# A change to a kernel

A Trainium2 kernel in raw Bass. Each change is traced through the code before it is run; then its result is given, and at the end why.

## The inputs

From the reference program:

~~~python
kernel_name = 'mk_gnn_preln_d1_gnn_r64_127d04'
~~~

The reference program's inputs, by name, type and shape:

~~~text
x: float32 [100000, 128]
src: int32 [25000]
dst: int32 [25000]
edge_weight: float32 [25000]
L0_gnn_W1: float32 [128, 256]
L0_gnn_b1: float32 [256]
L0_gnn_Wrel2: float32 [256, 256]
L0_gnn_brel2: float32 [256]
L0_gnn_Wroot2: float32 [256, 256]
L0_gnn_Wrel3: float32 [256, 128]
L0_gnn_brel3: float32 [128]
L0_gnn_Wroot3: float32 [256, 128]
L0_gnn_g0: float32 [128]
L0_gnn_be0: float32 [128]
L0_gnn_g1: float32 [256]
L0_gnn_be1: float32 [256]
L0_gnn_g2: float32 [256]
L0_gnn_be2: float32 [256]
L0_gnn_g3: float32 [128]
L0_gnn_be3: float32 [128]
~~~

## The kernel

This version passes the check below. Parts that the changes do not touch are left out, as marked.

~~~python
from contextlib import ExitStack
import concourse.bass as bass
from concourse import mybir
FP = mybir.dt.float32
FR = mybir.dt.float32r
BF = mybir.dt.bfloat16
I32 = mybir.dt.int32
ALU = mybir.AluOpType
ACT = mybir.ActivationFunctionType
AXIS = mybir.AxisListType
P = 128
C = 128
TC = C + 2
G = 8
W = P * G
EG = 4
CW = P * EG
CH = W // CW
NS = 4
ES = 2
PS = 125
# ... lines 22 to 24 left out
TILES, CHUNKS = -(-NODES // W), -(-EDGES // CW)
MASK = -3.0e38
class Phase:
# ... lines 28 to 31 left out
    def sb(self, name, shape, dt=FP):
        return self.memory.enter_context(self.nc.sbuf_tensor(f"{self.name}_{name}", shape, dt))
    def pb(self, name, banks):
        return self.memory.enter_context(self.nc.psum_tensor(f"{self.name}_{name}", [128, banks, 512], FP))
# ... lines 36 to 39 left out
    def slots(self, name, n):
        return [self.sem(f"{name}{j}") for j in range(n)]
# ... lines 42 to 57 left out
def wait_use(eng, sem, i, per=1, upto=None, base=0):
    if isinstance(i, int) and i < 0:
        return
    eng.wait_ge(sem, i * per + (base + (per if upto is None else upto)))
def pipeline(eng, rounds, streams):
# ... lines 63 to 66 left out
    extra = max(-(-lag // slots) for slots, stages in streams for lag, _ in stages)
    def round_(i):
        for turn in range(most):
            for slots, stages in streams:
# ... lines 71 to 73 left out
                for lag, step in stages:
# ... lines 75 to 87 left out
def side_by_side(ph, rounds, works):
    block = ph.start()
    def run(eng, name):
        parts = [w[name](eng) for w in works if name in w]
        if parts:
            pipeline(eng, rounds, [(slots, stages) for slots, stages, _ in parts])
# ... lines 94 to 102 left out
    @block.scalar
    def _(act):
        run(act, "scalar")
    @block.tensor
    def _(pe):
        run(pe, "tensor")
    @block.vector
    def _(dve):
        run(dve, "vector")
def before(i, j, d, slots):
    return i - (d - j + slots - 1) // slots if d > j else i, (j - d) % slots
def build(nc, x, src, dst, ew, prm, out):
    N, E = x.shape[0], src.shape[0]
    NT, EC = TILES, CHUNKS
    NP, EP = NT * W, EC * CW
    DI = -(-NT // NS)
    ET, TS = EP // P, E // PS
    TB = -(-ET // 128)
    TR = ET // TB
    FULL = N // W * W
    PL = (N - FULL) // G
    LAST = E - (ET - 1) * P
    EI = DI
    assert (N, E) == (NODES, EDGES) and E == PS * TS and ET == TB * TR and FULL + PL * G == N and NT * ES == EC * NS
    H1 = prm["W1"].shape[1]
    BN = NT * CH + EC
    def dram(name, shape, dt=FP):
        return nc.dram_tensor(name, shape, dt, kind="Internal").ap()
    h0 = dram("h0_rows", (N + EP, TC))
    h1 = dram("h1_dense", (NT, C, 2, W))
    h2 = dram("h2_dense", (NT, C, 2, W))
    h3 = dram("h3_dense", (NT, C, 1, W))
# ... lines 135 to 141 stand in the diff
    r_rs = dram("row_rsqrt_deg_dst", (E,))
    r_neg_edge = dram("row_neg_edge", (EP,), BF)
    r_out = dram("row_out_node", (E,), I32)
    def tile_of(rows, k, tail=N):
        if isinstance(k, int) and k == NT - 1 and tail < NP:
            return rows[FULL:tail, :].rearrange("(p g) c -> p g c", g=G)
        return rows[0:NP if tail == NP else FULL, :].rearrange("(t p g) c -> t p g c", p=P, g=G)[k]
    def held(k):
        return PL if isinstance(k, int) and k == NT - 1 else P
    keep = ExitStack()
    with keep:
        def sb(name, shape, dt=FP):
            return keep.enter_context(nc.sbuf_tensor(name, shape, dt))
        ident = sb("ident", [128, 128])
        ones_row = sb("ones_row", [1, 128], BF)
        zero_row = sb("zero_row", [P, 2 * TC])
        w1 = sb("w1", [C, 1, H1])
        wroot = [None, None, None, sb("wroot3", [C, 2, C])]
        wrel = [None, None, sb("wrel2", [C, 2, H1]), sb("wrel3", [C, 2, C])]
        wfold = [None, None, sb("wroot2_fold", [C, 2, H1]), sb("wroot3_fold", [C, 2, C])]
        wparts = [sb(f"wroot2_{n}", [C, 2, H1], FR) for n in ("top", "rest")]
        bias = [None] + [sb(f"bias{n}", [C, k]) for n, k in ((1, 2), (2, 2), (3, 1))]
        bfold = [None] + [sb(f"bias{n}_fold", [C, k]) for n, k in ((1, 2), (2, 2), (3, 1))]
        gam = [sb(f"gamma{n}", [C, k]) for n, k in enumerate((1, 2, 2, 1))]
        bet = [sb(f"beta{n}", [C, k]) for n, k in enumerate((1, 2, 2, 1))]
        sca = [sb(f"bn_scale{n}", [C, k]) for n, k in enumerate((1, 2, 2, 1))]
        sft = [sb(f"bn_shift{n}", [C, k]) for n, k in enumerate((1, 2, 2, 1))]
        stats = sb("bn_stats_all", [C, 2, BN, 6])
        pos_c = sb("pos_cols", [P, ET], I32)
        out_c = sb("out_cols", [P, ET], I32)
        dst_c = sb("dst_cols", [P, ET], I32)
        inv_c = sb("inv_deg_src_cols", [P, ET])
# ... lines 174 to 181 left out
        def front_sb(name, shape, dt=FP):
            return front.enter_context(nc.sbuf_tensor(name, shape, dt))
        wroot[2], wfold[1] = front_sb("wroot2", [C, 2, H1]), front_sb("w1_fold", [C, 1, H1])
        mval = front_sb("map_values", [P, ET, 2])
        src_c = front_sb("src_cols", [P, ET], I32)
        ew_c = front_sb("weight_cols", [P, ET])
        gathered = {key: [keep.enter_context(nc.semaphore(f"sw_{key}{j}")) for j in range(n)]
                    for key, n in (("map", 1), ("rows", ES), ("x", ES), ("out", 1))}
        stood = [0] * ES
        STEPS, CONSTANTS = 27, 11
        with Phase(nc, "setup") as ph:
# ... lines 193 to 198 left out
            pos_i, pos_t = ph.sb("pos_i", [PS, TS], I32), ph.sb("pos_t", [P, ET], I32)
# ... lines 200 to 213 left out
            def rows_of(eng, to, row, done):
                eng.dma_start(to[:, 0, :], row[0:TR * P].rearrange("(t p) -> t p", p=P)).then_inc(done, 16)
                eng.dma_start(to[0:TR - 1, 1, :], row[TR * P:(ET - 1) * P].rearrange("(t p) -> t p", p=P)).then_inc(done, 16)
                eng.dma_start(to[TR - 1:TR, 1, 0:LAST], row[(ET - 1) * P:E].rearrange("(t p) -> t p", t=1)).then_inc(done, 16)
# ... lines 218 to 265 left out
            def _(pool):
# ... lines 267 to 275 left out
                pool.iota(pos_t[:, :], pattern=[[P, ET]], base=0, channel_multiplier=1).then_inc(cst, 1)
# ... lines 277 to 299 left out
            def _(dve):
# ... lines 301 to 308 left out
                link(dve.tensor_tensor_scan(pa[:, :], same[:, :], zeros[:, :], 1.0, ALU.mult, ALU.add))
                link(dve.tensor_tensor_scan(sc[:, :], same[:, :], w_b[:, :], 0.0, ALU.mult, ALU.add))
# ... lines 311 to 315 left out
                link(dve.tensor_tensor_scan(crow[:, 1:PS + 1], arow[:, :], brow[:, :], 0.0, ALU.mult, ALU.add))
                dve.wait_ge(ps_, 3)
                link(dve.tensor_copy(carry[:, :], pst3[0:PS, 0, 0:1]))
                dve.tensor_tensor_scan(dif[:, :], same[:, :], w_b[:, :], carry[:, 0:1], ALU.mult, ALU.add).then_inc(fill, 1)
                dve.wait_ge(fill, 3)
                link(dve.tensor_scalar(deg[:, :], dif[:, :], 1.0, None, ALU.add))
                link(dve.tensor_scalar(root[:, :].bitcast(I32), deg[:, :].bitcast(I32), 1, None, ALU.logical_shift_right))
                link(dve.tensor_scalar(root[:, :].bitcast(I32), root[:, :].bitcast(I32), -1, RSQRT_SEED, ALU.mult, ALU.add))
                for _ in range(3):
                    link(dve.scalar_tensor_tensor(halves[:, :], root[:, :], -0.5, deg[:, :], ALU.mult, ALU.mult))
                    link(dve.tensor_tensor(halves[:, :], halves[:, :], root[:, :], ALU.mult))
                    link(dve.scalar_tensor_tensor(root[:, :], halves[:, :], 1.5, root[:, :], ALU.add, ALU.mult))
# ... lines 328 to 330 left out
                link(dve.tensor_scalar(pos_n[:, :], pos_i[:, :], float(N), None, ALU.add))
                link(dve.tensor_tensor(dif[:, :], d_b[:, :], pos_n[:, :], ALU.subtract))
                link(dve.tensor_tensor(dif[:, :], dif[:, :], last[:, :], ALU.mult))
                link(dve.tensor_tensor(sidx[:, :], dif[:, :], pos_n[:, :], ALU.add))
                link(dve.tensor_scalar(neg[:, :], last[:, :], -MASK, MASK, ALU.mult, ALU.add))
                assert done[0] == STEPS
                dve.tensor_copy(mval[:, :, 0], pos_t[:, :])
                dve.tensor_reduce(last_sum[:, :], last[:, :], AXIS.X, ALU.add).then_inc(counted, 1)
# ... lines 339 to 341 left out
                dve.tensor_scalar(neg_share[:, :], pst[0:128, 0, 0:1], float(NP - N), -1.0 / N, ALU.add, ALU.mult).then_inc(counted, 1)
# ... lines 343 to 347 left out
                link(dve.tensor_reduce(count[:, 0, :], above[:, :, :], AXIS.X, ALU.add))
                link(dve.tensor_scalar(count[:, 1, :], count[:, 0, :], float(DI - 2), None, ALU.min))
                link(dve.tensor_copy(rounds_first[:, :, :], count[:, :, :]))
                for n, t in enumerate((src_c[:, :], dst_c[:, :], ew_c[:, :], out_c[:, :], mval[:, :, 1])):
# ... lines 352 to 355 left out
                    dve.tensor_copy(t, pst4[0:P, n, 0:ET])
# ... lines 357 to 359 left out
        def norm_rows(ph, stored):
            got, mom, nrm, hn = (ph.slots(f"ln_{n}", NS) for n in ("rows", "moments", "scales", "normalised"))
            step, summed = ph.slots("ln_step", NS), ph.slots("ln_summed", NS)
            preset, kept = ph.sem("ln_preset"), ph.sem("ln_kept")
            xt, ho = ph.sb("ln_x", [P, NS, G, C]), ph.sb("ln_ho", [P, NS, G, TC])
            bs = ph.sb("ln_bs", [P, NS, G, 6])
            sm, df, q, ve, nm, rs, nb = (ph.sb(f"ln_{n}", [P, NS, G]) for n in ("sum", "dif", "q", "ve", "nmean", "rstd", "nbias"))
            ps = ph.pb("ln_ps", 1)
            def sync(sp):
                def load(i, j):
                    wait_use(sp, hn[j], i - 1)
                    k = i * NS + j
                    sp.dma_start(xt[0:held(k), j, :, :], tile_of(x, k)).then_inc(got[j], 16)
# ... lines 373 to 380 left out
            def vector(dve):
                dve.memset(ho[:, :, :, C:C + 1], float(EP)).then_inc(preset, 1)
                dve.memset(ho[:, :, :, C + 1:TC], 1.0).then_inc(preset, 1)
                def moments_of(i, j, between=None):
                    wait_use(dve, got[j], i, 16)
                    for g in range(G):
                        ins = dve.bn_stats(bs[:, j, g, :], xt[:, j, g, :])
# ... lines 388 to 392 left out
                def pair_steps(a):
                    part = slice(a, a + 2)
                    bits = lambda t: t[:, part, :].bitcast(I32)
                    v, y, t = ve[:, part, :], rs[:, part, :], df[:, part, :]
                    todo = [
                        lambda: [dve.tensor_tensor(sm[:, part, :], bs[:, part, :, 1], bs[:, part, :, 4], ALU.add),
                                 dve.tensor_tensor(df[:, part, :], bs[:, part, :, 1], bs[:, part, :, 4], ALU.subtract),
                                 dve.tensor_tensor(q[:, part, :], bs[:, part, :, 2], bs[:, part, :, 5], ALU.add)],
                        lambda: [dve.tensor_scalar(nm[:, part, :], sm[:, part, :], -0.5, None, ALU.mult),
                                 dve.tensor_scalar(q[:, part, :], q[:, part, :], 1.0 / C, EPS, ALU.mult, ALU.add),
                                 dve.scalar_tensor_tensor(df[:, part, :], df[:, part, :], 0.25, df[:, part, :], ALU.mult, ALU.mult)],
                        lambda: [dve.tensor_tensor(ve[:, part, :], q[:, part, :], df[:, part, :], ALU.add)]]
                    todo += [lambda: [dve.tensor_scalar(bits(rs), bits(ve), 1, None, ALU.logical_shift_right)],
                             lambda: [dve.tensor_scalar(bits(rs), bits(rs), -1, RSQRT_SEED, ALU.mult, ALU.add)]]
                    todo += 3 * [lambda: [dve.scalar_tensor_tensor(t, y, -0.5, v, ALU.mult, ALU.mult)],
                                 lambda: [dve.tensor_tensor(t, t, y, ALU.mult)],
                                 lambda: [dve.scalar_tensor_tensor(y, t, 1.5, y, ALU.add, ALU.mult)]]
                    todo += [lambda: [dve.tensor_tensor(nb[:, part, :], nm[:, part, :], rs[:, part, :], ALU.mult)]]
# ... lines 411 to 439 left out
            def scalar(act):
                act.wait_ge(preset, 2)
                def normalise(i, j):
# ... lines 443 to 445 left out
                    for g in range(G):
                        ins = act.activation(ho[:, j, g, 0:C], xt[:, j, g, :], ACT.Relu, bias=nb[:, j, g:g + 1], scale=rs[:, j, g:g + 1])
                    ins.then_inc(hn[j], 1)
                return NS, [(2, normalise)], None
            def tensor(pe):
                def gram(i, j):
                    wait_use(pe, hn[j], i)
                    k = i * NS + j
                    rows = held(k)
                    first, final = isinstance(k, int) and k == 0, isinstance(k, int) and k == NT - 1
                    for g in range(G):
                        ins = pe.matmul(ps[:, 0, 0:TC], ho[0:rows, j, g, 0:C], ho[0:rows, j, g, :],
# ... lines 458 to 466 left out
        def map_scatter(ph, stored):
            gate, sem = ph.sem("ms_gate"), gathered["map"][0]
            def gpsimd(pool):
                def end():
                    for t in range(ET):
                        if t % (ES * EG) == 0:
                            gated(pool, stored, t // (ES * EG), 16)
                            pool.sem_inc(gate, 1)
                        rows = P if t < ET - 1 else LAST
                        pool.indirect_dma_start(h0[:, :], bass.IndirectOffsetOnAxis(ap=out_c[0:rows, t:t + 1], axis=0),
                                                mval[0:rows, t, :], None, element_offset=C).then_inc(sem, 16)
                    pool.wait_ge(sem, 16 * ET)
                return NS, [], end
            return dict(gpsimd=gpsimd)
        def dense_rows(ph, ps):
            got, flag, msk, tu, ev, mm, rl, st, sto = (ph.slots(f"dn_{n}", NS) for n in (
                "in", "flag", "masked", "turned", "column", "product", "relu", "stat", "stored"))
            gate = ph.sem("dn_gate")
# ... lines 485 to 487 left out
            def sync(sp):
                def load(i, j):
                    wait_use(sp, tu[j], i - 1, CH)
                    sp.dma_start(ht[:, j, :, :], tile_of(h0, i * NS + j, NP)).then_inc(got[j], 16)
# ... lines 492 to 498 left out
            def tensor(pe):
                def turn(i, j):
                    wait_use(pe, msk[j], i)
                    i1, j1 = before(i, j, 1, NS)
                    for c in range(CH):
                        wait_use(pe, ev[j1], i1, CH, c + 1)
                        for g in range(EG):
                            ins = pe.transpose(ps[:, c, g * P:(g + 1) * P], ht[:, j, c * EG + g, 0:C], ident[:, :])
# ... lines 507 to 540 left out
            def vector(dve):
                def mask(i, j):
                    wait_use(dve, got[j], i, 16)
# ... lines 544 to 546 left out
                def statistics(i, j):
                    for u in range(per):
                        m, c = divmod(u, CH)
                        wait_use(dve, rl[j], i, per, u + 1)
                        dve.sem_inc(gate, 1)
# ... lines 552 to 554 left out
        def edge_rows(ph, ps):
            names = "coefficients turned column spread message scan self z dst_product dst_relu dst_stat rows rows_out in_same in_mask used"
            co_s, tu, ev, spr, msg, scn, slf, zz, mm_d, rl_d, st_d, tr, ev_t, in_s, in_m, used = (ph.slots(f"ed_{x}", ES) for x in names.split())
            half, sto_d, sto_t, sto_h = (ph.slots(f"ed_{x}", ES) for x in ("half", "dst_stored", "rows_stored", "src_stored"))
            gate, gate_c, gate_d, gate_l, z0 = (ph.sem(f"ed_{x}") for x in ("gate", "gate_coefficients", "gate_stat", "gate_load", "zero_set"))
            gat = gathered["rows"]
            ts, td = ph.sb("ed_src_rows", [P, ES, EG, TC]), ph.sb("ed_dst_rows", [P, ES, EG, TC])
            co = ph.sb("ed_coef", [P, ES, 2, EG])
            xs, ms, se, xd = (ph.sb(f"ed_{n}", [C, ES, CW]) for n in ("src", "message", "sum", "dst"))
            ss, mk = ph.sb("ed_same", [C, ES, CW], BF), ph.sb("ed_mask", [1, ES, CW], BF)
            ho, tb = ph.sb("ed_ho", [C, ES, 2, CW]), ph.sb("ed_rows", [P, ES, EG, C])
            zero = ph.sb("ed_zero", [C, 1])
            tiles = tab[1][0:EP, :].rearrange("(k g p) c -> k p g c", p=P, g=EG)
            TURN, SPREAD, FIRST, SECOND = 4, 5, 6, 7
            HALVES = 2 * ES
            def chunk(step, part=None):
                def at(i, j):
                    if part is None:
                        step(i, j // 2, j % 2)
                    elif j % 2 == part:
                        step(i, j // 2)
                return at
            def gpsimd(pool):
                def end():
                    for k in range(EC):
# ... lines 580 to 582 left out
                        pool.sem_inc(gate, 1)
                        for to, idx in ((ts, src_c), (td, dst_c)):
                            for g in range(EG):
                                t = k * EG + g
                                pool.indirect_dma_start(to[:, j, g, :], None, h0[0:N, :],
                                                        bass.IndirectOffsetOnAxis(ap=idx[:, t:t + 1], axis=0)).then_inc(gat[j], 16)
                return ES, [], end
            def sync(sp):
                def load(i, j):
# ... lines 592 to 594 left out
                    sp.sem_inc(gate_l, 1)
# ... lines 596 to 601 left out
                def store_table(i, j):
                    k = i * ES + j
                    wait_use(sp, ev_t[j], i)
                    sp.dma_start(tiles[k], tb[:, j, :, :]).then_inc(sto_t[j], 16)
# ... lines 606 to 609 left out
                def end():
                    for j in range(ES):
                        for s in (sto_h, sto_t, sto_d):
                            sp.wait_ge(s[j], 16 * uses(ES, j))
                return HALVES, [(3, chunk(load, 0)), (5, chunk(store_src, 0)), (8, chunk(store_table, 0)), (8, chunk(store_dst, 1))], end
            def tensor(pe):
                def turn(i, j, part):
                    if part == 0:
                        wait_use(pe, gat[j], i, 16 * 2 * EG)
# ... lines 619 to 622 left out
                    for g in range(EG):
                        ins = pe.transpose(ps[:, TURN, g * P:(g + 1) * P], (ts, td)[part][:, j, g, 0:C], ident[:, :])
                    ins.then_inc(tu[j], 1)
                def spread(i, j, part):
                    if part == 0:
# ... lines 628 to 632 left out
                    for g in range(EG):
                        ins = pe.transpose(ps[:, SPREAD, g * P:(g + 1) * P], co[:, j, part, g:g + 1].broadcast_to([P, C]), ident[:, :])
                    ins.then_inc(spr[j], 1)
                def table(i, j):
# ... lines 637 to 639 left out
                    for g in range(EG):
# ... lines 641 to 655 left out
            def scalar(act):
                def columns(i, j, part):
                    wait_use(act, tu[j], i, 2, part + 1)
                    if part == 0:
# ... lines 660 to 663 left out
                    act.activation((xs, xd)[part][:, j, :], ps[:, TURN, 0:CW], ACT.Identity, bias=sft[0][:, 0:1],
                                   scale=sca[0][:, 0:1]).then_inc(ev[j], 1)
                def table_out(i, j):
                    wait_use(act, sto_t[j], i - 1, 16)
                    wait_use(act, tr[j], i)
                    act.activation(tb[:, j, :, :], ps[:, FIRST, 0:EG * C].rearrange("p (g c) -> p g c", g=EG), ACT.Copy).then_inc(ev_t[j], 1)
# ... lines 670 to 676 left out
            def vector(dve):
                dve.memset(zero[:, :], 0.0).then_inc(z0, 1)
                dve.wait_ge(z0, 1)
                def coefficients(i, j):
                    at = bass.ds((i * ES + j) * EG, EG)
                    wait_use(dve, gat[j], i, 16 * 2 * EG)
                    wait_use(dve, spr[j], i - 1, 2)
                    dve.sem_inc(gate_c, 1)
# ... lines 685 to 691 left out
                def sums(i, j):
# ... lines 693 to 703 left out
                    dve.tensor_tensor_scan(se[:, j, :], ss[:, j, :], ms[:, j, :], start, ALU.mult, ALU.add).then_inc(scn[j], 1)
                def self_loop(i, j):
# ... lines 706 to 710 left out
                    dve.tensor_tensor(xd[:, j, :], xd[:, j, :], se[:, j, :], ALU.add).then_inc(zz[j], 1)
                def statistics(i, j):
                    for m in range(2):
                        wait_use(dve, rl_d[j], i, 2, m + 1)
                        dve.sem_inc(gate_d, 1)
                        dve.bn_stats(stats[:, m, NT * CH + i * ES + j, :], ho[:, j, m, :]).then_inc(st_d[j], 1)
                return HALVES, [(2, chunk(coefficients, 0)), (5, chunk(sums, 0)), (5, chunk(self_loop, 1)), (8, chunk(statistics, 1))], None
            for j in range(ES):
                stood[j] += 16 * 2 * EG * uses(ES, j)
            return dict(sync=sync, gpsimd=gpsimd, tensor=tensor, vector=vector, scalar=scalar)
        def dense_layer(ph, n, kb, mb, h_in, h_out, ps):
# ... lines 722 to 724 left out
            got, mm, rl = ph.slots("dn_in", NS), ph.slots("dn_product", NS), ph.slots("dn_relu", NS)
            st, sto, gate = ph.slots("dn_stat", NS), ph.slots("dn_stored", NS), ph.sem("dn_gate")
# ... lines 727 to 733 left out
            def sync(sp):
                def load(i, j):
                    wait_use(sp, mm[j], i - 1, per)
                    k = i * NS + j
                    sp.dma_start(hi[:, j, :, :], h_in[k]).then_inc(got[j], 16)
# ... lines 739 to 745 left out
            def tensor(pe):
                def products(i, j):
                    wait_use(pe, got[j], i, 16)
# ... lines 749 to 778 left out
            def vector(dve):
                def statistics(i, j):
                    for u in range(per):
                        m, c = divmod(u, CH)
                        wait_use(dve, rl[j], i, per, u + 1)
                        dve.sem_inc(gate, 1)
                        dve.bn_stats(stats[:, m, (i * NS + j) * CH + c, :], ho[:, j, m, c * CW:(c + 1) * CW]).then_inc(st[j], 1)
                return NS, [(ahead + 1, statistics)], None
            def vector_split(dve):
                def parts(i, j):
                    wait_use(dve, got[j], i, 16)
# ... lines 790 to 796 left out
                        wait_use(dve, spl[j], i, 2 * kb * CH, 2 * u + 1)
                        dve.tensor_tensor(rest[:, j % 2, k, cc], x_u, top_u.bitcast(FP), ALU.subtract).then_inc(spl[j], 1)
                return NS, [(late, parts)], None
            work = dict(sync=sync, tensor=tensor, scalar=scalar, vector=vector)
            return (dict(vector=vector_split), work) if split else work
        def edge_layer(ph, n, ps, slots):
            kb, mb = 2, (2, 1)[n - 2]
            ks = n - 1
            l_turn, l_src, l_sum, l_rel, l_dst, l_out = {2: (1, 2, 3, 4, 5, 6), 3: (1, 1, 2, 2, 3, 4)}[n]
            base = list(stood)
            in_a, in_b, in_c = ph.slots("ed_in_a", slots), ph.slots("ed_in_b", slots), ph.slots("ed_in_c", slots)
            copied, gate, gate_d = ph.slots("ed_copied", slots), ph.sem("ed_gate"), ph.sem("ed_gate_d")
            gate_l = ph.sem("ed_gate_load")
            gat = gathered["rows"]
            sems = "turned z src_product src_relu src_stored affine message scan rel rel_out"
            tu, zz, mm_s, rl_s, sto_s, aff, msg, scn, mm_r, ev_r = (ph.slots(f"ed_{x}", slots) for x in sems.split())
            mm_d, rl_d, st_d, sto_d, tr, ev_t, sto_t = (ph.slots(f"ed_{x}", slots) for x in
                                                        "dst_product dst_relu dst_stat dst_stored rows rows_out rows_stored".split())
            ss = ph.sb("ed_same", [C, slots, CW], BF)
            cf = ph.sb("ed_coef", [C, slots, CW])
            xa = ph.sb("ed_xa", [C, slots, kb, CW])
            se = ph.sb("ed_sum", [C, slots, kb, CW])
            hd_in = ph.sb("ed_hd", [C, slots, kb, CW])
            mk = ph.sb("ed_mask", [1, slots, CW], BF)
            ho_d = ph.sb("ed_ho", [C, slots, mb, CW])
            hsi = ph.sb("ed_hs", [C, slots, max(ks, 1), CW])
            zero = ph.sb("ed_zero", [C, 1])
            z0 = ph.sem("ed_zero_set")
            tg = ph.sb("ed_gathered", [P, slots, EG, ks * C])
            ho_s = ph.sb("ed_ho_src", [C, slots, 2, CW])
            for j in range(slots):
                stood[j] += 16 * EG * uses(slots, j)
            if n == 2:
# ... lines 830 to 836 stand in the diff
            BS, BD, BT, BG = 3, 5, 7, 2
            def sync(sp):
                def load_source(i, j):
                    k = i * slots + j
                    wait_use(sp, mm_s[j], i - 1, 2)
                    sp.dma_start(hsi[:, j, :, :], hs[n - 2][k]).then_inc(in_a[j], 16)
                    if n == 2:
                        sp.dma_start(inv[:, j, :], line(r_isrc, k)).then_inc(in_a[j], 16)
                def load_rows(i, j):
                    k = i * slots + j
                    wait_use(sp, scn[j], i - 1, kb)
                    sp.sem_inc(gate_l, 1)
                    sp.dma_start(ss[:, j, :], line(r_same, k)).then_inc(in_b[j], 16)
                    sp.dma_start(cf[:, j, :], line(r_ew, k)).then_inc(in_b[j], 16)
                def load_dst(i, j):
                    k = i * slots + j
                    wait_use(sp, mm_d[j], i - 1, mb)
                    sp.dma_start(hd_in[:, j, :, :], hd[n - 1][k]).then_inc(in_c[j], 16)
                    sp.dma_start(mk[:, j, :], by_chunk(r_neg_edge)[k]).then_inc(in_c[j], 16)
                return slots, [(l_src, load_source), (l_sum, load_rows), (l_dst, load_dst)], None
            def gpsimd(pool):
                def end():
                    for k in range(EC):
                        i, j = divmod(k, slots)
                        wait_use(pool, tu[j], i - 1, ks)
                        pool.sem_inc(gate, 1)
                        for g in range(EG):
# ... lines 864 to 876 stand in the diff
                    wait_use(pe, gat[j], i, 16 * EG, base=base[j])
                    i1, j1 = before(i, j, 1, slots)
                    wait_use(pe, zz[j1], i1, 2)
                    for g in range(EG):
                        ins = pe.transpose(ps[:, BG, g * P:(g + 1) * P], tg[:, j, g, :], ident[0:P, 0:P])
                    ins.then_inc(tu[j], 1)
                def source(i, j):
                    i1, j1 = before(i, j, 1, slots)
                    if n == 2:
                        wait_use(pe, zz[j], i, 2)
                    else:
                        wait_use(pe, in_a[j], i, 16)
                        wait_use(pe, gat[j], i, 16 * EG, base=base[j])
                    for m in range(2):
                        wait_use(pe, rl_s[j1], i1, 2, m + 1)
                        o = ps[:, BS + m, 0:CW]
                        if n == 3:
                            for g in range(EG):
                                ins = pe.matmul(ps[:, BS + m, g * P:(g + 1) * P], tg[:, j, g, m * C:(m + 1) * C], ident[0:P, 0:P],
                                                start=g == 0, stop=False, is_transpose=True, skip_group_check=True)
                            ins.then_inc(tu[j], 1)
                        for k in range(ks):
                            w = w1 if n == 2 else wfold[2]
                            ins = pe.matmul(o, w[:, k, m * C:(m + 1) * C], hsi[:, j, k, :],
                                            start=n == 2 and k == 0, stop=k == ks - 1, skip_group_check=n == 3)
                        ins.then_inc(mm_s[j], 1)
                def rel(i, j):
                    i1, j1 = before(i, j, 1, slots)
                    for m in range(mb):
                        wait_use(pe, rl_d[j1], i1, mb, m + 1)
                        for k in range(kb):
                            wait_use(pe, scn[j], i, kb, k + 1)
# ... lines 909 to 944 left out
                stages = [(l_dst, table(0))] if n < 3 else []
                stages += [(l_dst, dst)]
                stages += [(l_dst, table(1))] if n == 2 else []
                stages += [(l_turn, turn)] if n == 2 else []
                stages += [(l_src, source)] if n > 1 else []
                stages += [(l_rel, rel)] if n == 2 else []
                return slots, stages, None
            def vector(dve):
                dve.memset(zero[:, :], 0.0).then_inc(z0, 1)
                dve.wait_ge(z0, 1)
                def source_z(i, j):
# ... lines 956 to 959 left out
                    dve.tensor_tensor(hsi[:, j, 0, :], hsi[:, j, 0, :], ps[:, BG, 0:CW], ALU.add).then_inc(zz[j], 1)
                def sums(i, j):
                    wait_use(dve, in_b[j], i, 32)
                    for k in range(kb):
                        wait_use(dve, aff[j], i, kb, k + 1)
                        dve.tensor_tensor(xa[:, j, k, :], xa[:, j, k, :], cf[:, j, :], ALU.mult).then_inc(msg[j], 1)
                    if n == 2:
                        wait_use(dve, mm_r[j], i - 1, mb)
                    else:
                        wait_use(dve, mm_d[j], i - 1, mb)
                    i1, j1 = before(i, j, 1, slots)
                    wait_use(dve, scn[j1], i1, kb)
                    for k in range(kb):
                        wait_use(dve, msg[j], i, kb, k + 1)
                        fresh = isinstance(i1, int) and i1 < 0
                        start = zero[:, 0:1] if fresh else se[:, j1, k, CW - 1:CW]
                        dve.tensor_tensor_scan(se[:, j, k, :], ss[:, j, :], xa[:, j, k, :], start, ALU.mult, ALU.add).then_inc(scn[j], 1)
                def statistics(i, j):
                    for m in range(mb):
                        wait_use(dve, rl_d[j], i, mb, m + 1)
                        dve.sem_inc(gate_d, 1)
                        dve.bn_stats(stats[:, m, NT * CH + i * slots + j, :], ho_d[:, j, m, :]).then_inc(st_d[j], 1)
                stages = [(l_dst, statistics)]
                stages += [(l_turn, source_z)] if n == 2 else []
                stages += [(l_sum, sums)]
                return slots, stages, None
            def scalar(act):
                def store_source(i, j):
                    wait_use(act, rl_s[j], i, 2)
                    act.dma_start(hs[1][i * slots + j], ho_s[:, j, :, :]).then_inc(sto_s[j], 16)
                def store_dst(i, j):
                    wait_use(act, rl_d[j], i, mb)
                    act.dma_start(hd[n][i * slots + j], ho_d[:, j, :, :]).then_inc(sto_d[j], 16)
# ... lines 993 to 1006 stand in the diff
                    if n == 2:
                        wait_use(act, sto_s[j], i - 1, 16)
                    for m in range(2):
                        wait_use(act, mm_s[j], i, 2, m + 1)
                        b = bias[1] if n == 2 else bfold[2]
                        act.activation(ho_s[:, j, m, :], ps[:, BS + m, 0:CW], ACT.Relu, bias=b[:, m:m + 1]).then_inc(rl_s[j], 1)
                def affine(i, j):
                    wait_use(act, scn[j], i - 1, kb)
                    for k in range(kb):
                        wait_use(act, rl_s[j], i, 2, k + 1)
                        act.activation(xa[:, j, k, :], ho_s[:, j, k, :], ACT.Identity, bias=sft[n - 1][:, k:k + 1],
                                       scale=sca[n - 1][:, k:k + 1]).then_inc(aff[j], 1)
                def rel_out(i, j):
                    wait_use(act, tr[j], i - 1, halves)
                    for m in range(2):
                        wait_use(act, mm_r[j], i, 2, m + 1)
                        act.activation(ag[:, j, m, :], ps[:, BD + m, 0:CW], ACT.Copy).then_inc(ev_r[j], 1)
                def table_out(half):
                    def rows_out(i, j):
                        if half == 0:
                            wait_use(act, sto_t[j], i - 1, 16)
                        wait_use(act, tr[j], i, halves, half + 1)
                        act.activation(tb[:, j, half * hg:(half + 1) * hg, :],
                                       ps[0:P, BT, 0:hg * kb * C].rearrange("p (g c) -> p g c", g=hg), ACT.Copy).then_inc(ev_t[j], 1)
                    return rows_out
                def dst_relu(i, j):
                    wait_use(act, sto_d[j], i - 1, 16)
                    wait_use(act, st_d[j], i - 1, mb)
                    b = bfold[n]
                    for m in range(mb):
                        wait_use(act, mm_d[j], i, mb, m + 1)
                        act.activation(ho_d[:, j, m, :], ps[:, BD + m, 0:CW], ACT.Relu, bias=b[:, m:m + 1]).then_inc(rl_d[j], 1)
                stages = [(l_dst, table_out(0))] if n < 3 else []
                stages += [(l_dst, dst_relu)]
                stages += [(l_dst, table_out(1))] if n == 2 else []
# ... lines 1042 to 1048 stand in the diff
            ratio = groups * CW / N
            steps_to_var = blocks + 10 if n else 7
            shared = n == 1 or n == 2
            with Phase(nc, f"fold{n}") as ph:
                s, pwd, pd = ph.sem("steps"), ph.sem("pow"), ph.sem("bias")
                mv = ph.sb("mv", [C, blocks, 2])
                t1, t2, t3 = (ph.sb(f"t{k}", [C, blocks]) for k in (1, 2, 3))
                ps = ph.pb("ps", 2)
                sq = ph.sb("sq", [C, blocks])
                v3 = ph.pb("v3", 2) if shared else None
                diag = ph.sb("diag", [C, C]) if n == 0 else None
                if n == 1:
                    inv_t, turned, inv_rows, inv_out = ph.pb("inv_t", 1), ph.sem("turned"), ph.sb("inv_rows", [TR, TB, P]), ph.sem("inv_out")
                    evicted = ph.sem("evicted")
                block = ph.start()
                @block.scalar
                def _(act):
                    if n == 1:
                        act.wait_ge(turned, TB)
                        for b in range(TB):
                            act.activation(inv_rows[:, b, :], inv_t[0:TR, 0, b * P:(b + 1) * P], ACT.Copy).then_inc(evicted, 1)
                        act.wait_ge(evicted, TB)
                        act.dma_start(r_isrc.rearrange("(b t p) -> t b p", b=TB, p=P), inv_rows[:, :, :]).then_inc(inv_out, 16)
                        act.wait_ge(inv_out, 16)
                @block.vector
                def _(dve):
                    done = [0]
                    def link(ins):
                        done[0] += 1
                        ins.then_inc(s, 1)
                        dve.wait_ge(s, done[0])
                    if n == 0:
                        link(dve.tensor_tensor(diag[:, :], moments[:, 0:C], ident[:, :], ALU.mult))
                        link(dve.tensor_reduce(t2[:, :], diag[:, :], AXIS.X, ALU.add))
# ... lines 1083 to 1085 left out
                    else:
                        for b in range(blocks):
                            dve.bn_aggr(mv[:, b, :], stats[:, b, 0:groups, :].rearrange("p g s -> p (g s)")).then_inc(s, 1)
# ... lines 1089 to 1092 left out
                        link(dve.tensor_tensor(t2[:, :], var, t1[:, :], ALU.add))
                        link(dve.tensor_scalar(t2[:, :], t2[:, :], ratio, None, ALU.mult))
                        link(dve.tensor_scalar(t1[:, :], mean, ratio, None, ALU.mult))
                    if n:
                        link(dve.scalar_tensor_tensor(t1[:, :], quiet[n][:, :], neg_share[:, 0:1], t1[:, :], ALU.mult, ALU.add))
                        link(dve.tensor_tensor(sq[:, :], quiet[n][:, :], quiet[n][:, :], ALU.mult))
                        link(dve.scalar_tensor_tensor(t2[:, :], sq[:, :], neg_share[:, 0:1], t2[:, :], ALU.mult, ALU.add))
# ... lines 1100 to 1103 left out
                    link(dve.tensor_scalar(t2[:, :], t2[:, :], 0.0, EPS, ALU.max, ALU.add))
# ... lines 1105 to 1117 left out
                    for m in range(b_in.shape[1]):
                        dve.wait_ge(pd, m + 1)
                        link(dve.tensor_tensor(b_out[:, m:m + 1], b_in[:, m:m + 1], ps[:, m, 0:1], ALU.add))
                    if n == 0:
                        link(dve.tensor_scalar(quiet[1][:, :], b_out[:, :], 0.0, None, ALU.max))
                    if shared:
                        nb = b_in.shape[1]
                        for m in range(nb):
                            dve.wait_ge(pd, nb + m + 1)
                            link(dve.scalar_tensor_tensor(quiet[n + 1][:, m:m + 1], v3[:, m, 0:1], b_out[:, m:m + 1], zeros_c[:, :], ALU.add, ALU.max))
                @block.gpsimd
                def _(pool):
                    pool.wait_ge(s, steps_to_var)
                    pool.tensor_tensor(t3[:, :], t2[:, :], mhalf[:, 0:blocks], ALU.pow).then_inc(pwd, 1)
                @block.tensor
                def _(pe):
                    if n == 1:
                        for b in range(TB):
                            pe.transpose(inv_t[0:TR, 0, b * P:(b + 1) * P], inv_c[:, b * TR:(b + 1) * TR], ident[:, :]).then_inc(turned, 1)
                    if weight is None:
                        return
                    pe.wait_ge(s, steps_to_var + 3)
                    for m in range(b_in.shape[1]):
                        for k in range(blocks):
                            ins = pe.matmul(ps[:, m, 0:1], weight[:, k, m * C:(m + 1) * C], sft[n][:, k:k + 1],
                                            start=k == 0, stop=k == blocks - 1)
                        ins.then_inc(pd, 1)
                    if shared:
                        pe.wait_ge(s, steps_to_var + 3 + blocks)
                        for m in range(b_in.shape[1]):
                            for k in range(2):
                                ins = pe.matmul(v3[:, m, 0:1], folded[:, k, m * C:(m + 1) * C], quiet[n][:, k:k + 1], start=k == 0, stop=k == 1)
                            ins.then_inc(pd, 1)
        def output(ph, name, slots, groups, bank0, ps):
            dense = name == "od"
# ... lines 1153 to 1174 stand in the diff
                    sp.dma_start(tile_of(out, k), ot[0:held(k), j, :, :]).then_inc(sto[j], 16)
                def end():
                    for j in range(slots):
                        sp.wait_ge(sto[j], 16 * uses(slots, j))
# ... lines 1179 to 1184 stand in the diff
                            gated(pool, dense_stored, k // ES, 16)
                        pool.sem_inc(gate, 1)
                        for t in range(k * EG, (k + 1) * EG):
                            rows = P if t < ET - 1 else LAST
                            pool.indirect_dma_start(out[:, :], bass.IndirectOffsetOnAxis(ap=out_c[0:rows, t:t + 1], axis=0),
                                                    rows_dst[0:rows, t, :], None).then_inc(gathered["out"][0], 16)
                    pool.wait_ge(gathered["out"][0], 16 * ET)
                return slots, [], None if dense else end
            def scalar(act):
                def affine(i, j):
                    wait_use(act, got[j], i, 16)
                    act.activation(hi[:, j, :], hi[:, j, :], ACT.Identity, bias=sft[3][:, 0:1], scale=sca[3][:, 0:1]).then_inc(aff[j], 1)
                return slots, [(0, affine)], None
            def tensor(pe):
                def turn(i, j):
                    wait_use(pe, aff[j], i)
                    i2, j2 = before(i, j, 2, slots)
                    wait_use(pe, sm[j2], i2, banks)
                    for b in range(banks):
                        for g in range(gb):
                            e = (b * gb + g) * P
                            ins = pe.transpose(ps[0:P, bank0 + (j % 2) * banks + b, g * C:(g + 1) * C], hi[:, j, e:e + P], ident[:, :])
                        ins.then_inc(tr[j], 1)
# ... lines 1208 to 1214 stand in the diff
                        wait_use(dve, tr[j], i, banks, b + 1)
# ... lines 1216 to 1222 stand in the diff
            stored = ph.slots("ln_stored", NS)
            side_by_side(ph, DI, [norm_rows(ph, stored), map_scatter(ph, stored)])
        fold(0, 1, 0, w1, wfold[1], bias[1], bfold[1])
        with Phase(nc, "l1") as ph:
            ps = ph.pb("ps", 8)
            side_by_side(ph, DI, [edge_rows(ph, ps), dense_rows(ph, ps)])
        fold(1, 2, BN, wroot[2], wfold[2], bias[2], bfold[2])
        front.close()
        with Phase(nc, "l2") as ph:
            ps = ph.pb("ps", 8)
            splitting, dense = dense_layer(ph, 2, 2, 2, h1, h2, ps)
            side_by_side(ph, DI, [splitting, edge_layer(ph, 2, ps, ES), dense])
        fold(2, 2, BN, wroot[3], wfold[3], bias[3], bfold[3])
        with Phase(nc, "l3") as ph:
            ps = ph.pb("ps", 8)
            side_by_side(ph, DI, [edge_layer(ph, 3, ps, ES), dense_layer(ph, 3, 2, 1, h2, h3, ps)])
        fold(3, 1, BN, None, None, None, None)
        with Phase(nc, "out") as ph:
            ps = ph.pb("ps", 6)
            rows_dst = ph.sb("rows_dst", [P, ET, C])
            dense_stored = ph.slots("od_stored", NS)
            side_by_side(ph, DI, [output(ph, "od", NS, G, 0, ps), output(ph, "oe", ES, EG, 4, ps)])
def kernel(**inputs):
    import numpy as np
    import concourse.bacc as bacc
    from concourse.bass_utils import run_bass_kernel_spmd as run
    nc = bacc.Bacc("TRN2", target_bir_lowering=False, num_devices=1)
    arrays, aps = {}, {}
    for name in inputs:
        a = np.ascontiguousarray(inputs[name])
        arrays["in_" + name] = a
        aps[name] = nc.dram_tensor("in_" + name, a.shape, mybir.dt.from_np(a.dtype), kind="ExternalInput").ap()
# ... lines 1255 to 1260 left out
~~~

## The check

Each version is built for the chip and then run in the instruction-level simulator with its race detector on. The run must end, and the outputs must be finite and agree with the reference within bounds. A version can fail by a data race, a semaphore race, a deadlock, NaN or inf, wrong values, a read of memory that it has not written, or a refusal by the build. The simulator fills memory that was never written with NaN and refuses most reads of bytes that still belong to an earlier tile.

## Change 1, to the kernel above

~~~diff
--- before.py
+++ after.py
@@ -135,7 +135,6 @@
     hs = [dram(f"h{n}_src", (EC, C, k, CW)) for n, k in ((0, 1), (1, 2))]
     hd = [None] + [dram(f"h{n}_dst", (EC, C, k, CW)) for n, k in ((1, 2), (2, 2), (3, 1))]
     tab = [None] + [dram(f"agg_rows{n}", (EP + P, k * C)) for n, k in ((1, 1), (2, 2))]
-    x_dst = dram("x_dst", (EC, P, EG, C))
     r_same = dram("row_same", (EP,), BF)
     r_ew = dram("row_weight", (EP,))
     r_isrc = dram("row_inv_deg_src", (EP,))
@@ -830,7 +829,6 @@
                 inv = ph.sb("ed_inv", [C, slots, CW])
                 ag = ph.sb("ed_rel", [C, slots, 2, CW])
                 tb = ph.sb("ed_rows", [P, slots, EG, kb * C])
-                xr, x_in, x_out = ph.sb("ed_x_rows", [P, slots, EG * C]), gathered["x"], ph.slots("ed_x_stored", slots)
                 tiles = tab[n][0:EP, :].rearrange("(t g p) c -> t p g c", p=P, g=EG)
                 halves = kb
                 hg = EG // halves
@@ -864,13 +862,6 @@
                             t = k * EG + g
                             pool.indirect_dma_start(tg[:, j, g, :], None, tab[n - 1][:, :],
                                                     bass.IndirectOffsetOnAxis(ap=pos_c[:, t:t + 1], axis=0)).then_inc(gat[j], 16)
-                        if n == 2:
-                            wait_use(pool, x_out[j], i - 1, 16)
-                            pool.sem_inc(gate, 1)
-                            for g in range(EG):
-                                t = k * EG + g
-                                pool.indirect_dma_start(xr[:, j, g * C:(g + 1) * C], None, x[:, :],
-                                                        bass.IndirectOffsetOnAxis(ap=dst_c[:, t:t + 1], axis=0)).then_inc(x_in[j], 16)
                 return slots, [], end
             def tensor(pe):
                 def turn(i, j):
@@ -993,14 +984,11 @@
                 def store_table(i, j):
                     wait_use(act, ev_t[j], i, halves)
                     act.dma_start(tiles[i * slots + j], tb[:, j, :, :]).then_inc(sto_t[j], 16)
-                def store_x(i, j):
-                    wait_use(act, x_in[j], i, 16 * EG)
-                    act.dma_start(x_dst[i * slots + j].rearrange("p g c -> p (g c)"), xr[:, j, :]).then_inc(x_out[j], 16)
                 def end():
                     for j in range(slots):
                         act.wait_ge(sto_d[j], 16 * uses(slots, j))
                         if n == 2:
-                            for s in (sto_t, sto_s, x_out):
+                            for s in (sto_t, sto_s):
                                 act.wait_ge(s[j], 16 * uses(slots, j))
                 def source_relu(i, j):
                     wait_use(act, aff[j], i - 1, kb)
@@ -1042,7 +1030,7 @@
                 stages += [(l_src, source_relu), (l_src, affine)]
                 stages += [(l_rel, rel_out)] if n == 2 else []
                 stages += [(l_src + 1, store_source)] if n == 2 else []
-                stages += [(l_out, store_table), (2, store_x)] if n == 2 else []
+                stages += [(l_out, store_table)] if n == 2 else []
                 return slots, stages + [(l_out, store_dst)], end
             return dict(sync=sync, gpsimd=gpsimd, tensor=tensor, vector=vector, scalar=scalar)
         def fold(n, blocks, groups, weight, folded, b_in, b_out):
@@ -1153,22 +1141,20 @@
             banks = max(groups // EG, 1)
             gb = groups // banks
             h_in = h3 if dense else hd[3]
-            got, gx = ph.slots(f"{name}_in", slots), ph.slots(f"{name}_x", slots)
+            got, gx = ph.slots(f"{name}_in", slots), ph.slots(f"{name}_x", slots) if dense else gathered["x"]
             aff, tr, sm = (ph.slots(f"{name}_{n}", slots) for n in ("affine", "turned", "summed"))
             sto, gate = dense_stored, ph.sem(f"{name}_gate")
             hi = ph.sb(f"{name}_hi", [C, slots, groups * P])
-            xt = ph.sb(f"{name}_xt", [P, slots, groups, C])
+            xt = ph.sb(f"{name}_xt", [P, slots, groups, C]) if dense else None
             ot = ph.sb(f"{name}_ot", [P, slots, groups, C]) if dense else None
             def sync(sp):
                 def load(i, j):
                     k = i * slots + j
                     wait_use(sp, tr[j], i - 1, banks)
                     sp.dma_start(hi[:, j, :], h_in[k].rearrange("c a w -> c (a w)")).then_inc(got[j], 16)
-                    wait_use(sp, sm[j], i - 1, banks)
                     if dense:
+                        wait_use(sp, sm[j], i - 1, banks)
                         sp.dma_start(xt[0:held(k), j, :, :], tile_of(x, k)).then_inc(gx[j], 16)
-                    else:
-                        sp.dma_start(xt[:, j, :, :], x_dst[k]).then_inc(gx[j], 16)
                 def store(i, j):
                     k = i * slots + j
                     wait_use(sp, sm[j], i, banks)
@@ -1179,6 +1165,11 @@
                 return slots, [(0, load)] + ([(slots - 1, store)] if dense else []), end if dense else None
             def gpsimd(pool):
                 def end():
+                    for t in range(ET):
+                        if t % EG == 0 and t >= EG * slots:
+                            pool.wait_ge(gx[t // EG % slots], 16 * EG * (t // EG // slots))
+                        pool.indirect_dma_start(rows_dst[:, t, :], None, x[:, :],
+                                                bass.IndirectOffsetOnAxis(ap=dst_c[:, t:t + 1], axis=0)).then_inc(gx[t // EG % slots], 16)
                     for k in range(EC):
                         pool.wait_ge(sm[k % slots], k // slots + 1)
                         if k % ES == 0:
@@ -1208,7 +1199,7 @@
                 return slots, [(0, turn)], None
             def vector(dve):
                 def add(i, j):
-                    wait_use(dve, gx[j], i, 16)
+                    wait_use(dve, gx[j], i, 16 if dense else 16 * EG)
                     if dense:
                         wait_use(dve, sto[j], i - 1, 16)
                     for b in range(banks):
@@ -1216,7 +1207,7 @@
                         part = slice(b * gb, (b + 1) * gb)
                         rows = ot[:, j, part, :] if dense else rows_dst[:, bass.ds((i * slots + j) * groups, groups), :]
                         dve.tensor_tensor(rows, ps[0:P, bank0 + (j % 2) * banks + b, 0:gb * C].rearrange("p (g c) -> p g c", g=gb),
-                                          xt[:, j, part, :], ALU.add).then_inc(sm[j], 1)
+                                          xt[:, j, part, :] if dense else rows, ALU.add).then_inc(sm[j], 1)
                 return slots, [(0, add)], None
             return dict(sync=sync, gpsimd=gpsimd, scalar=scalar, tensor=tensor, vector=vector)
         with Phase(nc, "norm") as ph:
~~~

### Trace

1. The hunks in order.
 - DRAM `x_dst` goes.
 - `edge_layer`, n == 2: SBUF `xr`, the alias `x_in` and the semaphores `x_out` go.
 - Pool's `edge_layer` `end` loses its second gather, with its wait on `x_out` and its `gate` increment.
 - ScalarE loses `store_x`, the `x_out` wait in `end`, and the stage `(2, store_x)`.
 - `output`: for "oe", `gx` becomes `gathered["x"]` and `xt` becomes None.
 - SP's `load` keeps its `sm` wait and x load only for "od".
 - Pool's `end` gains ET gathers from `x` into `rows_dst`.
 - DVE's `add` waits for `16 * EG` on `gx` in "oe" and takes `rows` as its second input.

2. Removed names in layer 2. `xr`, `x_in`, `x_out` and `store_x` have no printed use left: the tuple in ScalarE's `end` is now `(sto_t, sto_s)`, and the stage list holds only `(l_out, store_table)`. `x_dst` was read only by the removed `else` branch of `load`. The pipeline's `extra` is a maximum over lags. The dropped stage had lag 2 and `l_out` is 6 for n == 2, so that term does not move.

3. Waits that went with the removed blocks in layer 2. Pool's remaining gather into `tg` still has `wait_use(pool, tu[j], i - 1, ks)`, which protects `tg`. The dropped `x_out` wait protected `xr`. Nothing left in layer 2 depended on Pool having passed it.

4. Binding of `gx`. The line is `got, gx = ph.slots(...), ph.slots(...) if dense else gathered["x"]`. The conditional binds inside the second tuple element, so `got` is always a slot list. `gathered["x"]` has ES = 2 semaphores, and "oe" is built with `slots` = ES = 2. Does the semaphore start at zero in the out phase? Its only earlier increments were the removed layer 2 gathers, `.then_inc(x_in[j], 16)`. No printed line now touches it before `output`, so a base of 0 is right.

5. Pool's gather by hand. EP = EC*CW and CW = 4*128, so ET = EP // P = 4*EC.
 - t = 0..3: no wait, since t < 8; slot 0 rises to 64.
 - t = 4..7: slot 1 rises to 64.
 - t = 8: 8 % 4 == 0 and 8 >= 8, so the wait is on `gx[0] >= 64 * (2 // 2)` = 64. Then t = 8..11 raise slot 0 to 128.
 - t = 12: wait on `gx[1] >= 64`.
 - t = 16: wait on `gx[0] >= 128`.
 - The last chunk, k = EC-1, waits for 64*(k//2) on slot k % 2.

 Each wait asks for exactly what earlier chunks of that slot give, so Pool cannot stall on itself.

6. DVE's side. `wait_use(dve, gx[j], i, 16 * EG)` waits for 64*i + 64. At i = 0, j = 0 that is 64, the four gathers t = 0..3, and `rows` is `ds((0*2+0)*4, 4)` = t 0..3. At i = 0, j = 1 it is t 4..7 on slot 1. At i = 5, j = 1 it is 384 on slot 1, chunk 11, t 44..47; Pool maps t = 44 to 11 % 2 = 1, so that agrees. The final chunk follows the same formula because EC = NT*ES/NS, asserted at the top of `build`.

7. Can different increments meet one wait? Four DMAs share a semaphore and finish in any order, and the Trainium skill's page "DMA: Bandwidth & Descriptors" warns that two in-flight transfers sharing a semaphore can fill each other's counts. Here the wait is for the sum of all four. Chunk k+2 on the same slot is issued only after `pool.wait_ge(gx[...], 64 * (k+2)//2)`, which is the full count through chunk k. So 64*(i+1) is reachable only by all DMAs of chunks up to i. DVE may lag while Pool increments further, but the value never falls and no line clears it. A lagging waiter cannot be met early.

8. Data order on `rows_dst`. Each column t is gathered once, so no gather overwrites a slot in use. The gather writes before the `gx` count; DVE reads and rewrites after it; Pool's scatter reads after `pool.wait_ge(sm[k % slots], k // slots + 1)`. With banks = max(4 // 4, 1) = 1, each add increments `sm` once, so chunk k is covered. That chain orders all three accesses on completion semaphores, not on queue order.

9. Is the in-place add legal? Output `rows` and the second input `rows` are the same access pattern, [128, 4, 128] fp32, and the first input is one PSUM bank with `gb` = 4, viewed as [128, 4, 128]. The page "PSUM — Partial Sum Buffer" allows a VectorE instruction one PSUM tensor input, and there is one. Only one input is in SBUF, and each element is read and written at the same address, so there is no shifted overlap. `part` is slice(0, 4), so the whole-chunk `rows` matches the old `xt[:, j, part, :]`.

10. Values. Old path: `x` gathered by `dst_c[:, t:t+1]` into `xr`, stored to `x_dst[k]` as [P, EG, C], loaded into `xt[:, j]`. New path: the same index column places row g of chunk k at `rows_dst[:, k*4+g, :]`. The operand is the same. Padding rows of the last t use indices from the setup copy over all P partitions of `dst_c`, and the scatter still takes only `rows = LAST` there. `dst_c` is allocated by `sb` under `keep`, not by `front_sb`, so `front.close()` leaves it intact.

11. SP's lost `sm` wait in "oe". It stood before the `xt` load. `hi[:, j, :]` keeps `wait_use(sp, tr[j], i - 1, banks)`: the transposes are the last readers of `hi`, and `affine` comes before them through `aff`. PSUM reuse is held by PE's own `wait_use(pe, sm[j2], i2, banks)`. For "od", the `sm` wait still precedes the load of `xt`.

12. Is there a cycle? Pool does all gathers before any scatter, and those gathers wait only for earlier gathers. DVE waits for gathers, `tr` and, in "od", loads and stores by SP. None of these needs a scatter, so Pool later finds `sm` and `dense_stored` advancing.

13. Neighbours on Pool. The new wait stands directly before an indirect DMA, whereas the printed gathers elsewhere put a `sem_inc(gate, 1)` between. Is that increment needed for order? The same DMA page says that a semaphore wait takes place on the issuing sequencer before dispatch, so the wait holds the descriptor generation of that DMA and of later ones. What else the gate may serve is not visible in the printed lines. At most two chunks, eight gathers, are outstanding, so the descriptor load is bounded.

14. Space and memory reuse. Layer 2 and the out phase both shrink; `rows_dst` existed before. Its first bytes are now written by a gather near the phase's start instead of by DVE; it is a phase tensor entered before `side_by_side`, and earlier work belongs to earlier phases. `Phase`'s closing code is left out.

15. Weighing. No fault was found. The riskiest new access is the in-place add on `rows_dst`, closed by `wait_use(dve, gx[j], i, 16 if dense else 16 * EG)` together with Pool's per-slot wait. What doubt remains lies in the ungated wait before the gather and in the left-out lines. The forecast is that the version will pass.

Verdict before the run: it passes the check (chance of passing: 86 in 100).

### Result

The version passed the check. It also gave the right result on a Trainium2 chip.

## Why change 1 passed

A near version failed with a semaphore race:

~~~text
SemaphoreRace: DVE (I-15300) waits for semaphore $103 sw_x0 >= 64, which can be met by Pool (I-13074) (incremented it to 16), Pool (I-13077) (incremented it to 32), Pool (I-13080) (incremented it to 48), Pool (I-13083) (incremented it to 64) and also by Pool (I-13146) (incremented it to 208), Pool (I-13149) (incremented it to 224), Pool (I-13152) (incremented it to 240), Pool (I-13155) (incremented it to 256): on hardware the wait may pass after either.
~~~

From that version to this one:

~~~diff
--- before.py
+++ after.py
@@ -1167,4 +1167,6 @@
                 def end():
                     for t in range(ET):
+                        if t % EG == 0 and t >= EG * slots:
+                            pool.wait_ge(gx[t // EG % slots], 16 * EG * (t // EG // slots))
                         pool.indirect_dma_start(rows_dst[:, t, :], None, x[:, :],
                                                 bass.IndirectOffsetOnAxis(ap=dst_c[:, t:t + 1], axis=0)).then_inc(gx[t // EG % slots], 16)
~~~

The weak place is a semaphore shared by four gathers per chunk, with chunks k and k+2 on the same slot. DVE waits for `16 * EG` = 64 on `gx[0]` for its first chunk.

Without the per-slot wait, Pool can issue gathers of several chunks on one slot before the first chunk's have landed. The message then lists two sets that can meet `sw_x0 >= 64`: the four increments to 16, 32, 48 and 64, and also those to 208, 224, 240 and 256. The second set is slot 0's fourth chunk (192 + 16 up to 256). Gathers in flight together complete in no fixed order, so a count of 64 need not mean that chunk 0 has landed.

The passing version adds `pool.wait_ge(gx[t // EG % slots], 16 * EG * (t // EG // slots))`. At t = 8 Pool waits for 64 on slot 0 before it issues the next four gathers on that slot; at t = 16 it waits for 128. Each slot therefore has only one chunk in flight, and 64 * (i + 1) means every gather through that chunk is complete.

The deciding rule, that two DMAs in flight sharing a semaphore can fill each other's counts, comes from the skill page "DMA: Bandwidth & Descriptors"; the message confirms it here. The passing version also gave the right result on a chip; the near version on a chip is not run.

The trace in hindsight. The forecast was right. Step 7 decided it: it asked whether different increments can meet one wait and closed on Pool's full count before the slot's next chunk. Step 5's values (64 at t = 8, 128 at t = 16) and step 6's 384 for chunk 11 recount correctly. Step 7 writes the threshold as `64 * (k+2)//2`, which read as code gives 96 at k = 1; the code's `16 * EG * (t // EG // slots)` is 64 * ((k+2)//2), 64 there, the full count through chunk 1 on slot 1. Step 10 rests partly on left-out lines for the padding values of `dst_c`, and step 14 for the closing of a phase. The result settles step 13's doubt about a gather with no `gate` increment after its wait: simulator and chip both accept it. It also settles the in-place add of step 9 for this shape.

To carry over. When a change moves gathers so that several chunks share a completion semaphore and the consumer waits for each chunk's count rather than for the total, check that the issuing engine waits for the full count of the slot's earlier chunk, or for something that follows the consumer's wait on that chunk, before it issues the next one on that slot; there a correct threshold on the consumer's side alone does not suffice.
